# A change to a kernel

A Trainium2 kernel in raw Bass. Each change is traced through the code before it is run; then its result is given, and at the end why.

## The inputs

From the reference program:

~~~python
kernel_name = 'mk_conv_preact_d1_conv_nchw256_r2_ec796a'
_drawn_inputs = setup_inputs
def setup_inputs(seed: int=0):
    np.random.seed(seed)
    _w = jnp.asarray
    def _rec_inputs():
        import jax
        import jax.numpy as jnp
        _gk = jax.random.key(seed)
        x = -0.0002928 + 1 * jax.random.normal(jax.random.fold_in(_gk, 1), (4, 128, 32, 32), jnp.float32)
        return x
    x = _rec_inputs()
    def _L0_conv_setup():
        import jax, jax.numpy as jnp
        import numpy as np
        THRESHOLD = 10.0
        K = 24
        EPS = 1e-09
        BN_EPS = 1e-05
        key = jax.random.key(seed)
        k0, k1, k2, k3 = jax.random.split(key, 4)
        B, C, H, W = (4, 128, 32, 32)
        x = jax.random.normal(k0, (B, C, H, W), jnp.float32)
        fc_w = jax.random.normal(k1, (C, C), jnp.float32) * (1.0 / np.sqrt(C))
        fc_b = jax.random.normal(k2, (C,), jnp.float32) * 0.01
        dist_w = jax.random.normal(k3, (32, C), jnp.float32) * (1.0 / np.sqrt(C))
        bn_gamma = jnp.ones((C,), jnp.float32)
        bn_beta = jnp.zeros((C,), jnp.float32)
        return {'x': x, 'fc_w': fc_w, 'fc_b': fc_b, 'dist_w': dist_w, 'bn_gamma': bn_gamma, 'bn_beta': bn_beta}
    _L0_conv_all = _L0_conv_setup()
    _L0_conv_in = {k: v for k, v in _L0_conv_all.items() if k in ('fc_w', 'fc_b', 'dist_w', 'bn_gamma', 'bn_beta')}
    del _L0_conv_all
    return {'x': x, 'L0_conv_fc_w': _L0_conv_in['fc_w'], 'L0_conv_fc_b': _L0_conv_in['fc_b'], 'L0_conv_dist_w': _L0_conv_in['dist_w'], 'L0_conv_bn_gamma': _L0_conv_in['bn_gamma'], 'L0_conv_bn_beta': _L0_conv_in['bn_beta']}
def setup_inputs(seed=0):
    import zlib
    import numpy as np
    out = dict(_drawn_inputs(seed))
    spreads = {'L0_conv_bn_gamma': (1.0, 0.2), 'L0_conv_bn_beta': (0.0, 0.1)}
    factors = {}
    for name, (base, spread) in spreads.items():
        noise = np.random.default_rng([zlib.crc32(name.encode()), seed]).standard_normal(out[name].shape)
        drawn = base * np.exp(spread * noise) if base else spread * noise
        out[name] = jnp.asarray(drawn.astype(out[name].dtype))
    for name, factor in factors.items():
        out[name] = (out[name] * factor).astype(out[name].dtype)
    return out
~~~

## The kernel

This version passes the check below. Parts that the changes do not touch are left out, as marked.

~~~python
from contextlib import ExitStack
import concourse.bass as bass
from concourse import mybir
from concourse.alu_op_type import AluOpType as ALU
import numpy as np
ACT = mybir.ActivationFunctionType
AX = mybir.AxisListType
F32 = mybir.dt.float32
BF16 = mybir.dt.bfloat16
F32R = mybir.dt.float32r
I32 = mybir.dt.int32
P = 128
B, C, N, E = 4, 128, 1024, 32
TILES = N // P
ALL = B * TILES
HALF = N // 2
TH = TILES // 2
PIECES = 3
T_PIECES = 2
NEAREST = 24
CHUNK = 64
CHUNKS = N // CHUNK
GROUP = 4
GN_EPS, BN_EPS = 1e-5, 1e-5
assert GN_EPS == BN_EPS
KEYS = 10
HS = TILES
HTS = 5
NEAR = 18
SCALE_AT = {TILES + 5: 0, 2 * TILES + 5: 1, 3 * TILES + 3: 2}
THRS = 8
FLAGS = 3
XBUFS = 3
AHEAD = 4
SCALE_STEPS = {1: 4, 2: 4, 3: 3}
EMB_STEPS = {1: 1, 6: 2, 11: 3}
X_MIDDLE = {0: (0, 0), 1: (0, 1), 5: (1, 0), 6: (1, 1), 10: (2, 0), 13: (2, 1), 20: (3, 0), 21: (3, 1)}
X_LOW = {0: (0, 0), 1: (0, 1), 5: (1, 0), 6: (1, 1), 11: (2, 0), 14: (2, 1), 20: (3, 0), 21: (3, 1)}
WIDEN_STEPS = [{7: (0, 1), 8: (2, 3), 9: (4, 5), 11: (6,), 12: (7,)}] * 2 +\
    [{7: (0, 1), 8: (2, 3), 9: (4, 5), 10: (6,), 11: (7,)}, {6: (0, 1), 7: (2, 3)}]
X_STEPS = {3: [(1, 0)], 4: [(1, 1)], 8: [(2, 0)], 9: [(2, 1)], 18: [(3, 0), (3, 1)]}
X_DRAINS = {0: [(0, 0), (0, 1)], 4: [(1, 0)], 5: [(1, 1)], 9: [(2, 0)], 10: [(2, 1)], 18: [(3, 0), (3, 1)]}
T_BLOCKS = HALF // (C + 1)
T_BANKS = -(-TILES // T_BLOCKS)
ROWS = E + 2
SECOND = P // 2
TURN = 3 * E
LAST_IN = -float(np.nextafter(np.float32(100), np.float32(200))) / 2
FIRST_OUT = -float(np.nextafter(np.float32(-2 * LAST_IN), np.float32(200))) / 2
UNDER = P - 0.5
UNDER_BITS = int(np.float32(UNDER).view(np.int32))
STEEP = 2.0 ** 80
KEY_SCALE = float(np.nextafter(np.float32(1), np.float32(0))) * STEEP
SELF_NOISE = 2.0 ** -11
SELF_MOST = 49.0
LOWEST = -3.0e38
HIGHEST = -1.0e-20
C_GROUP, C_IDENT, C_SQ, C_LR = 0, P, 2 * P, 3 * P
C_ONE = C_LR + 4
C_END = C_ONE + 1
def constants():
    c = np.zeros((P, C_END), np.float32)
    c[:, C_GROUP:C_GROUP + P] = np.kron(np.eye(P // GROUP), np.full((GROUP, GROUP), 1.0 / GROUP))
    c[:, C_IDENT:C_IDENT + P] = np.eye(P)
    c[:, C_ONE] = 1.0
    for row in (0, SECOND):
        for copy in (0, SECOND):
            c[row:row + E, C_SQ + copy + E:C_SQ + copy + E + 2] = -0.5
        c[row:row + E, C_LR] = c[row:row + E, C_LR + 2] = 1.0
        c[row + E, C_LR + 1] = c[row + E + 1, C_LR] = 1.0
        c[row + E, C_LR + 2] = c[row + E + 1, C_LR + 3] = 1.0
    return c
def halves():
    return [(h, slice(h * HALF, (h + 1) * HALF)) for h in range(2)]
def build(nc, x, fc_wT, fc_b, dist_wide, gamma, beta, const, norm_rows, inv_rows, out):
    ctx = ExitStack()
    with ctx:
        def sb(name, shape, dt=F32):
            return ctx.enter_context(nc.sbuf_tensor(name, shape, dt))
        def ps(name, shape, dt=F32):
            return ctx.enter_context(nc.psum_tensor(name, shape, dt))
        def sem(name):
            return ctx.enter_context(nc.semaphore(name))
        x_sb = sb("x_sb", [P, B, N])
        xn = sb("xn", [P, B, N])
        y = xn
        cst = sb("cst", [P, C_END])
        wT = sb("wT", [P, C])
        dW = sb("dW", [P, P])
        gb = sb("gb", [P, 2])
        bias = sb("bias", [P, 1])
        ident_b = sb("ident_b", [P, P], BF16)
        gn_stats = sb("gn_stats", [P, B, 2, 6])
        gn_mv = sb("gn_mv", [P, B, 2])
        gn_dm = sb("gn_dm", [P, B])
        gn_q = sb("gn_q", [P, B])
        gn_nm = sb("gn_nm", [P, B])
        gn_sd = sb("gn_sd", [P, B])
        gn_rs = sb("gn_rs", [P, B])
        eps_col = sb("eps_col", [P, 1])
        minus_half = sb("minus_half", [P, 2])
        warm = sb("warm", [P, 1])
        filler = sb("filler", [P, HALF], BF16)
        esq = sb("esq", [P, HALF])
        left = sb("left", [P, 2, N])
        right = sb("right", [P, 2, HALF])
        nsq = sb("nsq", [P, B, TILES])
        vast = sb("vast", [P, TILES])
        noise = sb("noise", [P, B, TILES])
        x32 = sb("x32", [P, N])
        xr32 = sb("xr32", [P, N])
        xp = sb("xp", [P, XBUFS, TILES, PIECES * C + 1], BF16)
        key = sb("key", [P, KEYS, N])
        cand = sb("cand", [P, 2, CHUNKS, 8])
        cwork = sb("cwork", [P, 2, CHUNKS * 8 + 8])
        top = sb("top", [P, THRS, 3, 8])
        bound = sb("bound", [P, THRS])
        marks = sb("marks", [P, THRS], BF16)
        one_b = sb("one_b", [P, 1], BF16)
        most = sb("most", [P, 1])
        least = sb("least", [P, 1])
        work = sb("work", [P, N])
        H = sb("H", [P, HS, N], BF16)
        HT = sb("HT", [P, HTS, TILES, P], BF16)
        wide = sb("wide", [P, 2, TILES, HALF], F32R)
        cs = sb("cs", [P, B, TILES])
        rdv = sb("rdv", [P, B, TILES])
        inv = sb("inv", [P, 2, P])
        rde = sb("rde", [P, TILES])
        t32 = sb("t32", [P, N])
        tp = sb("tp", [P, T_PIECES, N], F32R)
        dvb = sb("dvb", [P, 2, N])
        prod = sb("prod", [P, 2, HALF])
        bn_st = sb("bn_st", [P, B * 2 + 1, 6])
        bn_mv = sb("bn_mv", [P, 2])
        centre = sb("centre", [P, 2])
        bn_s = sb("bn_s", [P, 4])
        pg = ps("pg", [P, 2, HALF])
        pt = ps("pt", [P, T_BANKS, HALF])
        po = ps("po", [P, 2, HALF])
        misc = ps("misc", [P, HALF])
        names = ("const_in d_in w_in x_in0 x_in1 x_in23 out_done setup ones_cols gstat gmean gdm gvar gsd gscale "
                 "xn0_ready xn_ready filled drained po_filled po_drained e_sq n_filled l_made r_made norm_out "
                 "x_hi x_cast x_res x_mid "
                 "x_lo limited signed marked flagged flag_read noise_made key_used h_ready h_used bank_summed t_scaled t_hi "
                 "t_lo widened widened_last gvar_in bn_var rdv_ready turned inv_copied rdv_out dvb_in spread dvb_made o_ready o_used y_ready step slow_step stats_done bn_sd "
                 "bn_affine silu_done summed filler_set").split()
        s = {n: sem("s_" + n) for n in names}
        norm_in = [sem(f"s_norm_in{b}") for b in range(B)]
        ht_in = [sem(f"s_ht_in{i}") for i in range(HTS)]
        def x_cols(b, t, q, wide=C):
            at = q * C + (q > 0)
            return xp[:, b % XBUFS, t, at:at + wide]
        T_GROUPS = [[(0, 3), (3, 1)], [(4, 2), (6, 2)]]
        def flag_at(g, n):
            row = g % FLAGS * (E)
            return misc[row:row + 1, 0:n]
        def least_at(g):
            row = g % FLAGS * (E)
            return least[row:row + 1, 0:1]
        g_sums = [misc, misc, pt[:, 0, :]]
        block = ctx.enter_context(nc.Block())
        first_pairs = [("key", 0, t) for t in range(AHEAD)]
        def pairs_of_step(b, t):
            got = []
            k = b * TILES + t + AHEAD
            if k < ALL:
                got.append(("key", k // TILES, k % TILES))
            if (B - 1, 0) in X_STEPS.get(b * TILES + t, []):
                got.append(("x", B - 1, 0))
            return got
        pair = {f: p for p, f in enumerate(first_pairs + [f for b in range(B) for t in range(TILES)
                                                           for f in pairs_of_step(b, t)])}
        po_pair = {("emb", 0): 0, ("x", 0): 1, ("emb", 1): 2, ("x", 1): 3, ("emb", 2): 4, ("x", 2): 5, ("emb", 3): 6}
        def x_bank(b, h):
            return (po if ("x", b) in po_pair else pg)[:, h, :]
        GATHER = {(b, t): (b - 1, 8) for b in range(1, B - 1) for t in (5, 6, 7)}
        GATHER.update({(2, 0): (0, 8), (B - 1, 3): (1, 8)})
        GATHER.update({(B - 1, 4): (B - 2, 12), (B - 1, 5): (B - 2, 12), (B - 1, 6): (B - 2, 8)})
        GROUPS = [(a, a + 1) for a in range(0, ALL - 6, 2)] + [(a,) for a in range(ALL - 6, ALL)]
        LEAD = {g[0]: i for i, g in enumerate(GROUPS)}
        TAIL_OF = {g[-1]: i for i, g in enumerate(GROUPS)}
        RELEASE = {k: [] for k in range(ALL + 1)}
# ... lines 184 to 190 left out
        SCATTER = {k: [] for k in range(ALL)}
        for a in range(0, ALL - 6, 2):
            step = a + (4 if a >= NEAR else 5)
            SCATTER[step] += [a]
            SCATTER[step if (a + 2) % TILES == 0 else step + 1] += [a + 1]
        SCATTER[ALL - 3] += [ALL - 6]
        SCATTER[ALL - 2] += [ALL - 5]
        SCATTER[ALL - 1] += [ALL - 4]
        WIDEN = {k: [] for k in range(ALL)}
# ... lines 200 to 203 left out
        def parts(b):
            return [(0, HALF), (HALF, 3 * HALF // 2), (3 * HALF // 2, N)] if b == B - 1 else [(0, HALF), (HALF, N)]
        def out_bank(b, i):
            a, z = parts(b)[i]
            return (pt if b == B - 1 else po)[:, i, 0:z - a]
        FIRST = [(0, HALF // 2), (HALF // 2, HALF), (HALF, N)]
        SILUS = [(b, a, z) for b in range(B) for a, z in (FIRST if b == 0 else parts(b) if b == B - 1 else [(0, N)])]
        SUMS = [(b, a, z) for b in range(B) for a, z in (FIRST if b == 0 else parts(b))]
        def silus_before(b, z):
            return 1 + [sb == b and sa < z <= sz for sb, sa, sz in SILUS].index(True)
        @block.sync
        def _(sp):
            sp.dma_start(x_sb[:, 0, 0:HALF], x[0, :, 0:HALF]).then_inc(s["x_in0"], 16)
            sp.dma_start(cst[:, :], const).then_inc(s["const_in"], 16)
            sp.wait_ge(s["x_in0"], 32)
            sp.dma_start(x_sb[:, 1, :], x[1]).then_inc(s["x_in1"], 16)
            sp.dma_start(x_sb[:, 2:B, :], x[2:B].rearrange("b c n -> c b n")).then_inc(s["x_in23"], 16)
            def norms_out(b):
                sp.wait_ge(s["r_made"], b + 1)
                sp.dma_start(norm_rows[b, :].rearrange("(h n) -> h n", h=2),
                             right[E:SECOND + E + 1:SECOND, b % 2, :]).then_inc(s["norm_out"], 16)
            def norms_in(b):
                sp.wait_ge(s["norm_out"], 16 * (b + 1))
                sp.dma_start(nsq[:, b, :], norm_rows[b, :].rearrange("(t p) -> p t", p=P),
                             allow_slow_non_contiguous=True).then_inc(norm_in[b], 16)
            def inverse_out(b):
                sp.wait_ge(s["inv_copied"], b + 1)
                sp.dma_start(inv_rows[b, :].rearrange("(t p) -> t p", p=P), inv[TURN:TURN + TILES, b % 2, :])\
                    .then_inc(s["rdv_out"], 16)
            def inverse_in(b):
                if b > 1:
                    sp.wait_ge(s["o_used"], 2 * (b - 1))
                sp.wait_ge(s["rdv_out"], 16 * (b + 1))
                sp.dma_start(dvb[:, b % 2, :], inv_rows[b:b + 1, :].to_broadcast([P, N])).then_inc(s["dvb_in"], 16)
            def transpose(b, t):
                k = b * TILES + t
                if k >= HTS:
                    sp.wait_ge(s["widened"], k - HTS + 1)
                sp.wait_ge(s["h_ready"], k + 1)
                sp.dma_start_transpose(HT[:, k % HTS, :, :], H[:, k % HS, :]).then_inc(ht_in[k % HTS], 16)
# ... lines 244 to 247 left out
            for b in range(B):
                for t in range(TILES):
# ... lines 250 to 252 left out
                    if b > 0 and t == 3:
                        inverse_in(b - 1)
                    for step, image in EMB_STEPS.items():
                        if image > 1 and b * TILES + t == step - 1:
                            norms_out(image)
                        if image > 1 and b * TILES + t == step:
                            norms_in(image)
            for i, (b, a, z) in enumerate(SUMS):
                sp.wait_ge(s["summed"], i + 1)
                sp.dma_start(out[b, :, a:z], y[:, b, a:z]).then_inc(s["out_done"], 16)
            sp.wait_ge(s["out_done"], 16 * len(SUMS))
        @block.tensor
        def _(pe):
            ident = cst[:, C_IDENT:C_IDENT + P]
            group = cst[:, C_GROUP:C_GROUP + P]
            sqsum = cst[:, C_SQ:C_SQ + P]
            def group_means(k, a, z):
                pe.wait_ge(s["gstat"], k + 1)
                pe.matmul(g_sums[k][:, 0:z - a], group, gn_mv[:, a:z, 0], start=True, stop=True).then_inc(s["gmean"], 1)
            def group_variances(k, a, z):
                pe.wait_ge(s["gdm"], k + 1)
                pe.matmul(g_sums[k][:, B:B + z - a], group, gn_q[:, a:z], start=True, stop=True).then_inc(s["gvar"], 1)
            def bank_free(p, h):
                if p > 0:
                    pe.wait_ge(s["drained"], 2 * (p - 1) + h + 1)
            def po_free(item, h):
                if po_pair[item] > 0:
                    pe.wait_ge(s["po_drained"], 2 * (po_pair[item] - 1) + h + 1)
            def embed(b):
                pe.wait_ge(s["d_in"], 16)
                if b > 0:
                    pe.wait_ge(s["xn_ready"], b)
# ... lines 285 to 293 left out
            def norms(b):
                pe.wait_ge(s["e_sq"], b + 1)
                for h in range(2):
                    for row, half in ((0, h), (SECOND, 1 - h)):
                        rows = slice(row, row + SECOND)
                        src = slice(half * SECOND, half * SECOND + E)
                        mm = pe.matmul(po[rows, h, :], sqsum[src, rows], esq[src, :], start=False, stop=True,
                                       skip_group_check=True)
                    mm.then_inc(s["n_filled"], 1)
            def fill_x(b, h):
                if b == 0:
                    pe.wait_ge(s["w_in"], 16 * 4)
                if ("x", b) in po_pair:
                    po_free(("x", b), h)
                else:
                    bank_free(pair["x", b, 0], h)
                for i in range(TH):
                    n = h * HALF + i * P
                    mm = pe.matmul(x_bank(b, h)[:, i * C:(i + 1) * C], xn[:, b, n:n + P], wT[:, :], start=True, stop=True,
                                   skip_group_check=True)
                mm.then_inc(s["po_filled" if ("x", b) in po_pair else "filled"], 1)
            def fill_key(b, t):
                p = pair["key", b, t]
                if t == 0:
                    pe.wait_ge(s["r_made"], b + 1)
                    pe.wait_ge(s["l_made"], 2 * b + 2)
                for h in range(2):
                    bank_free(p, h)
                    rows = slice(h * SECOND, (h + 1) * SECOND)
                    at = (t * P + h * HALF) % N
                    pe.matmul(pg[:, h, :], left[rows, b % 2, at:at + P], right[rows, b % 2, :],
                              start=True, stop=True).then_inc(s["filled"], 1)
            def flag(k):
                if k not in TAIL_OF:
                    return
                i = TAIL_OF[k]
                n = len(GROUPS[i])
                pe.wait_ge(s["marked"], i + 1)
                if i >= FLAGS:
                    pe.wait_ge(s["flag_read"], i - FLAGS + 1)
                a = GROUPS[i][0] % THRS
                pe.matmul(flag_at(i, n), one_b[:, :], marks[:, a:a + n], start=True, stop=True,
                          skip_group_check=True).then_inc(s["flagged"], 1)
            def scatter(k):
                b, t = divmod(k, TILES)
                if t == 0:
                    pe.wait_ge(s["x_lo"], 2 * (b + 1))
                    if b == 0:
                        pe.wait_ge(s["ones_cols"], 1)
                        pe.wait_ge(s["gvar_in"], 1)
                    if b > 0:
# ... lines 345 to 379 left out
            def turn_inverse(b):
                pe.wait_ge(s["rdv_ready"], b + 1)
                if b > 0:
                    pe.wait_ge(s["inv_copied"], b)
                pe.matmul(misc[TURN:TURN + TILES, 2 * TILES:2 * TILES + P], rdv[:, b, :], ident, start=True, stop=True,
                          skip_group_check=True).then_inc(s["turned"], 1)
            def spread_inverse(b):
                pe.wait_ge(s["rdv_ready"], b + 1)
                for h in range(2):
                    pe.wait_ge(s["drained"], 2 * (len(pair) - 1) + h + 1)
                    for i in range(TH):
                        t = h * TH + i
                        mm = pe.matmul(pg[:, h, i * P:(i + 1) * P], rdv[:, b, t:t + 1].to_broadcast([P, P]), ident,
                                       start=True, stop=True, skip_group_check=True)
                    mm.then_inc(s["spread"], 1)
            def keep_busy(n):
                for i in range(n):
                    pe.matmul(pt[:, 1, :], filler[:, 0:P], filler[:, :], start=True, stop=True,
                              skip_group_check=True)
            pe.wait_ge(s["filler_set"], 1)
            keep_busy(12)
            pe.wait_ge(s["const_in"], 16)
            group_means(0, 0, 1)
            keep_busy(2)
            group_variances(0, 0, 1)
            keep_busy(4)
            embed(0)
            norms(0)
            group_means(1, 1, 2)
            keep_busy(3)
            fill_key(0, 0)
            group_variances(1, 1, 2)
            fill_key(0, 1)
            fill_key(0, 2)
            fill_key(0, 3)
            for h in range(2):
                fill_x(0, h)
            group_means(2, 2, B)
            keep_busy(3)
            for b in range(B):
                for t in range(TILES):
                    k = b * TILES + t
                    if k + AHEAD < ALL:
                        fill_key((k + AHEAD) // TILES, (k + AHEAD) % TILES)
                    early = k >= ALL - 3
                    if early:
                        flag(k - 1)
                    for kk in SCATTER[k]:
                        scatter(kk)
                    if k in EMB_STEPS:
                        embed(EMB_STEPS[k])
                    if k - 1 in EMB_STEPS:
                        norms(EMB_STEPS[k - 1])
                    for bb, h in X_STEPS.get(k, []):
                        fill_x(bb, h)
                    if k == 1:
                        group_variances(2, 2, B)
                    if b > 0 and t == SCALE_STEPS[b]:
                        turn_inverse(b - 1)
                    if (b, t) in GATHER:
                        gather(*GATHER[b, t])
                    if k > 0 and not early:
                        flag(k - 1)
            flag(ALL - 1)
            scatter(ALL - 3)
            scatter(ALL - 2)
            scatter(ALL - 1)
            spread_inverse(B - 1)
            gather(B - 1, len(parts(B - 1)) * T_PIECES * TILES)
        @block.scalar
        def _(act):
            act.dma_start(x_sb[:, 0, HALF:N], x[0, :, HALF:N]).then_inc(s["x_in0"], 16)
            act.dma_start(dW[:, :], dist_wide).then_inc(s["d_in"], 16)
            act.dma_start(wT[:, :], fc_wT).then_inc(s["w_in"], 16)
            act.dma_start(bias[:, :], fc_b).then_inc(s["w_in"], 16)
            act.dma_start(gb[:, 0:1], gamma).then_inc(s["w_in"], 16)
            act.dma_start(gb[:, 1:2], beta).then_inc(s["w_in"], 16)
            act.wait_ge(s["setup"], 1)
            act.activation(warm[:, :], eps_col[:, :], ACT.Sqrt)
            def group_sd(k, a, z):
                act.wait_ge(s["gvar"], k + 1)
                act.activation(gn_sd[:, a:z], g_sums[k][:, B:B + z - a], ACT.Sqrt, bias=eps_col[:, :]).then_inc(s["gsd"], 1)
            def squares(b):
                act.wait_ge(s["po_filled"], 2 * po_pair["emb", b] + 1)
                act.activation(esq[:, :], po[:, 0, :], ACT.Square).then_inc(s["e_sq"], 1)
            def copy_left(b, h):
                act.wait_ge(s["n_filled"], 2 * b + h + 1)
                act.activation(left[:, b % 2, h * HALF:(h + 1) * HALF], po[:, h, :], ACT.Identity,
                               scale=cst[:, C_LR:C_LR + 1], bias=cst[:, C_LR + 1:C_LR + 2]).then_inc(s["l_made"], 1)
            def copy_right(b):
                if b > 1:
                    act.wait_ge(s["norm_out"], 16 * (b - 1))
                act.activation(right[:, b % 2, :], po[:, 0, :], ACT.Identity, scale=cst[:, C_LR + 2:C_LR + 3],
                               bias=cst[:, C_LR + 3:C_LR + 4]).then_inc(s["r_made"], 1)
            def operands(b, h):
                copy_left(b, h)
                if h == 0:
                    copy_right(b)
                    act.wait_ge(s["r_made"], b + 1)
                act.wait_ge(s["l_made"], 2 * b + h + 1)
                act.sem_inc(s["po_drained"], 1)
            def first_operands():
                copy_left(0, 1)
                act.wait_ge(s["r_made"], 1)
                copy_left(0, 0)
                act.wait_ge(s["l_made"], 2)
                for h in range(2):
                    act.sem_inc(s["po_drained"], 1)
            def drain_x(b, h):
                cols = slice(h * HALF, (h + 1) * HALF)
                if ("x", b) in po_pair:
                    act.wait_ge(s["po_filled"], 2 * po_pair["x", b] + h + 1)
                else:
                    act.wait_ge(s["filled"], 2 * pair["x", b, 0] + h + 1)
                if b > 0:
                    act.wait_ge(s["x_lo"], 2 * (b - 1) + h + 1)
                act.activation(x32[:, cols], x_bank(b, h), ACT.Copy).then_inc(s["x_hi"], 1)
                act.wait_ge(s["x_hi"], 2 * b + h + 1)
                act.sem_inc(s["po_drained" if ("x", b) in po_pair else "drained"], 1)
            def drain_key(b, t):
                p = pair["key", b, t]
                k = b * TILES + t
                for h, cols in halves():
                    act.wait_ge(s["filled"], 2 * p + h + 1)
                    if h == 0 and k >= KEYS:
                        act.wait_ge(s["key_used"], k - KEYS + 1)
                    act.activation(key[:, k % KEYS, cols], pg[:, h, :], ACT.Copy).then_inc(s["drained"], 1)
            def adjacency(k):
                b, t = divmod(k, TILES)
                act.wait_ge(s["limited"], k + 1)
                if k >= HS:
                    act.wait_ge(s["h_used"], k - HS + 1)
                    act.wait_ge(ht_in[(k - HS) % HTS], 16 * ((k - HS) // HTS + 1))
                act.activation(H[:, k % HS, :], key[:, k % KEYS, :], ACT.Sigmoid, scale=KEY_SCALE,
                               bias=bound[:, k % THRS:k % THRS + 1], accum_out=cs[:, b, t:t + 1]).then_inc(s["signed"], 1)
            def mark(k):
                if k not in TAIL_OF:
# ... lines 517 to 521 left out
                if g[0] == 0:
                    act.wait_ge(s["setup"], 5)
                if k >= THRS:
                    act.wait_ge(s["flagged"], [k - THRS in g for g in GROUPS].index(True) + 1)
                act.activation(marks[:, at:at + len(g)], cs[:, b, t:t + len(g)], ACT.Sigmoid, scale=-STEEP,
                               bias=most[:, :]).then_inc(s["marked"], 1)
            def t_high(b):
                if b > 0:
                    act.wait_ge(s["o_ready"], 2 * b)
                for h, cols in halves():
                    act.wait_ge(s["t_scaled"], 2 * b + h + 1)
                    act.activation(tp[:, 0, cols], t32[:, cols], ACT.Copy).then_inc(s["t_hi"], 1)
            def copy_inverse(b):
                if b > 1:
                    act.wait_ge(s["rdv_out"], 16 * (b - 1))
                act.wait_ge(s["turned"], b + 1)
                act.activation(inv[TURN:TURN + TILES, b % 2, :], misc[TURN:TURN + TILES, 2 * TILES:2 * TILES + P], ACT.Copy)\
                    .then_inc(s["inv_copied"], 1)
            def widen_last():
                act.wait_ge(ht_in[(ALL - 1) % HTS], 16 * ((ALL - 1) // HTS + 1))
                act.activation(wide[:, 1, TH:TILES, HALF - P:HALF], HT[:, (ALL - 1) % HTS, TH:TILES, :], ACT.Copy)\
                    .then_inc(s["widened_last"], 1)
            def spread_copy(b):
                for h, cols in halves():
                    act.wait_ge(s["spread"], h + 1)
                    act.activation(dvb[:, b % 2, cols], pg[:, h, :], ACT.Copy).then_inc(s["dvb_made"], 1)
            group_sd(0, 0, 1)
            squares(0)
            first_operands()
            drain_key(0, 0)
            group_sd(1, 1, 2)
            drain_key(0, 1)
            drain_key(0, 2)
            act.activation(warm[:, :], eps_col[:, :], ACT.Sigmoid)
            drain_key(0, 3)
            for b in range(B):
                for t in range(TILES):
                    k = b * TILES + t
                    if k > 0:
                        adjacency(k - 1)
                        mark(k - 1)
                    if b > 0 and t == SCALE_STEPS[b] + 1:
                        t_high(b - 1)
                    if k - 2 in EMB_STEPS:
                        operands(EMB_STEPS[k - 2], 1)
                    if b > 0 and t == SCALE_STEPS[b] + 1:
                        copy_inverse(b - 1)
                    if k + AHEAD < ALL:
                        drain_key((k + AHEAD) // TILES, (k + AHEAD) % TILES)
                    if k in EMB_STEPS:
                        squares(EMB_STEPS[k])
                    if k - 1 in EMB_STEPS:
                        operands(EMB_STEPS[k - 1], 0)
                    for bb, h in X_DRAINS.get(k, []):
                        drain_x(bb, h)
            adjacency(ALL - 1)
            mark(ALL - 1)
            t_high(B - 1)
            widen_last()
            spread_copy(B - 1)
            act.activation(warm[:, :], eps_col[:, :], ACT.Silu)
            act.wait_ge(s["bn_affine"], 2)
            for b, a, z in SILUS:
                act.activation(y[:, b, a:z], y[:, b, a:z], ACT.Silu, scale=bn_s[:, 2:3],
                               bias=bn_s[:, 3:4]).then_inc(s["silu_done"], 1)
        @block.gpsimd
        def _(pool):
            pool.memset(filler[:, :], 1.0).then_inc(s["filler_set"], 1)
            pool.memset(eps_col[:, :], GN_EPS).then_inc(s["setup"], 1)
            pool.memset(minus_half[:, :], -0.5).then_inc(s["setup"], 1)
            pool.memset(one_b[:, :], 1.0).then_inc(s["setup"], 1)
            pool.memset(cwork[:, 1, CHUNKS * 8:CHUNKS * 8 + 8], LAST_IN).then_inc(s["setup"], 1)
            pool.memset(most[:, :], (NEAREST + 0.5) * STEEP).then_inc(s["setup"], 1)
            def normalise(b):
                pool.tensor_scalar(xn[:, b, :], x_sb[:, b, :], gn_nm[:, b:b + 1], gn_rs[:, b:b + 1],
                                   ALU.add, ALU.mult).then_inc(s["xn_ready"], 1)
            def x_tiles(a, h):
                return a[:, h * HALF:(h + 1) * HALF].rearrange("p (t c) -> p t c", c=C)
            def x_piece(b, h, q):
                return x_cols(b, slice(h * TH, (h + 1) * TH), q)
            def x_middle(b, h):
                pool.wait_ge(s["x_hi"], 2 * b + h + 1)
                if b >= XBUFS:
                    pool.wait_ge(s["h_used"], TILES * (b - XBUFS + 1))
                pool.tensor_copy(x_piece(b, h, 0), x_tiles(x32, h)).then_inc(s["x_cast"], 1)
                pool.wait_ge(s["x_cast"], 2 * b + h + 1)
                pool.tensor_tensor(x_tiles(xr32, h), x_tiles(x32, h), x_piece(b, h, 0), ALU.subtract)\
                    .then_inc(s["x_res"], 1)
                pool.wait_ge(s["x_res"], 2 * b + h + 1)
                pool.tensor_copy(x_piece(b, h, 1), x_tiles(xr32, h)).then_inc(s["x_mid"], 1)
            def x_low(b, h):
                pool.wait_ge(s["x_mid"], 2 * b + h + 1)
                pool.tensor_tensor(x_piece(b, h, 2), x_tiles(xr32, h), x_piece(b, h, 1), ALU.subtract)\
                    .then_inc(s["x_lo"], 1)
            def t_low(b):
                for h, cols in halves():
                    pool.wait_ge(s["t_hi"], 2 * b + h + 1)
                    pool.tensor_tensor(tp[:, 1, cols], t32[:, cols], tp[:, 0, cols].bitcast(F32), ALU.subtract)\
                        .then_inc(s["t_lo"], 1)
            def widen(k):
                b, t = divmod(k, TILES)
                pool.wait_ge(ht_in[k % HTS], 16 * (k // HTS + 1))
                if b > 0 and t % TH == 0:
                    pool.wait_ge(s["o_ready"], 2 * (b - 1) + t // TH + 1)
                pool.tensor_copy(wide[:, t // TH, :, t % TH * P:(t % TH + 1) * P], HT[:, k % HTS, :, :]).then_inc(s["widened"], 1)
            def widen_last():
                pool.wait_ge(ht_in[(ALL - 1) % HTS], 16 * ((ALL - 1) // HTS + 1))
                pool.tensor_copy(wide[:, 1, 0:TH, HALF - P:HALF], HT[:, (ALL - 1) % HTS, 0:TH, :]).then_inc(s["widened_last"], 1)
            def residual(b, h):
                pool.wait_ge(s["o_used"], 2 * b + h + 1)
                pool.tensor_tensor(y[:, b, h * HALF:(h + 1) * HALF], prod[:, h, :], xn[:, b, h * HALF:(h + 1) * HALF],
                                   ALU.add).then_inc(s["y_ready"], 1)
            def group_inverse():
                pool.wait_ge(s["gvar_in"], 1)
                pool.wait_ge(s["setup"], 2)
                pool.tensor_tensor(gn_rs[:, 2:B], gn_sd[:, 2:B], minus_half[:, :], ALU.pow).then_inc(s["gscale"], 1)
            def self_noise(b):
                pool.wait_ge(norm_in[b], 16)
                if b > 0:
                    pool.wait_ge(s["noise_made"], 3 * b)
                pool.tensor_scalar(vast[:, :], nsq[:, b, :], -SELF_MOST / SELF_NOISE, LOWEST, ALU.is_lt, ALU.mult)\
                    .then_inc(s["noise_made"], 1)
                pool.tensor_scalar(noise[:, b, :], nsq[:, b, :], SELF_NOISE, HIGHEST, ALU.mult, ALU.min)\
                    .then_inc(s["noise_made"], 1)
                pool.wait_ge(s["noise_made"], 3 * b + 2)
                pool.tensor_tensor(noise[:, b, :], noise[:, b, :], vast[:, :], ALU.add).then_inc(s["noise_made"], 1)
            self_noise(0)
            pool.wait_ge(s["gscale"], 2)
            pool.wait_ge(s["x_in1"], 16)
            normalise(1)
            pool.wait_ge(s["const_in"], 16)
            pool.tensor_copy(ident_b[:, :], cst[:, C_IDENT:C_IDENT + P]).then_inc(s["setup"], 1)
            for b in range(B):
                for t in range(TILES):
                    k = b * TILES + t
                    if k in X_MIDDLE:
                        x_middle(*X_MIDDLE[k])
                    if k in X_LOW:
                        x_low(*X_LOW[k])
                    if k == 3:
                        group_inverse()
                        pool.wait_ge(s["gscale"], 3)
                        pool.wait_ge(s["x_in23"], 16)
                        normalise(2)
                    if k == 7:
                        normalise(3)
                    if t == TILES - 2 and b + 1 < B:
                        self_noise(b + 1)
                    if b > 0 and t == SCALE_STEPS[b] + 1:
                        t_low(b - 1)
                    for kk in WIDEN[k]:
                        widen(kk)
                    if b > 1 and t in (5, 6):
                        residual(b - 2, t - 5)
            widen(ALL - 2)
            for h in range(2):
                residual(B - 2, h)
            widen_last()
            pool.wait_ge(s["bn_var"], 1)
            pool.tensor_tensor(bn_s[:, 1:2], bn_s[:, 0:1], minus_half[:, 0:1], ALU.pow).then_inc(s["bn_sd"], 1)
        @block.vector
        def _(dve):
            chain = [0]
            def signal(ins):
                chain[0] += 1
                ins.then_inc(s["step"], 1)
                return chain[0]
            def link(ins):
                dve.wait_ge(s["step"], signal(ins))
            def group_stats(a, z):
                for b in range(a, z):
                    for h in range(2):
                        ins = dve.bn_stats(gn_stats[:, b, h, :], x_sb[:, b, h * HALF:(h + 1) * HALF])
                return signal(ins)
            def group_moments(a, z):
                for b in range(a, z):
                    ins = dve.bn_aggr(gn_mv[:, b, :], gn_stats[:, b, :, :])
                ins.then_inc(s["gstat"], 1)
            def group_scale(k, a, z):
                dve.wait_ge(s["gmean"], k + 1)
                moved = signal(dve.tensor_tensor(gn_dm[:, a:z], gn_mv[:, a:z, 0], g_sums[k][:, 0:z - a], ALU.subtract))
                signal(dve.tensor_scalar(gn_nm[:, a:z], g_sums[k][:, 0:z - a], -1.0, None, ALU.mult))
                dve.wait_ge(s["step"], moved)
                for b in range(a, z):
                    ins = dve.scalar_tensor_tensor(gn_q[:, b:b + 1], gn_dm[:, b:b + 1], gn_dm[:, b:b + 1],
                                                   gn_mv[:, b:b + 1, 1], ALU.mult, ALU.add)
                ins.then_inc(s["gdm"], 1)
            def group_inverse(k, a, z):
                dve.wait_ge(s["gsd"], k + 1)
                dve.reciprocal(gn_rs[:, a:z], gn_sd[:, a:z]).then_inc(s["gscale"], 1)
            def candidates(k, chunks):
                if 0 in chunks:
                    dve.wait_ge(s["drained"], 2 * pair["key", k // TILES, k % TILES] + (1 if k == 0 else 2))
                for c in chunks:
                    if k == 0 and c == CHUNKS // 2:
                        dve.wait_ge(s["drained"], 2 * pair["key", 0, 0] + 2)
                    ins = dve.max(cand[:, k % 2, c, :], key[:, k % KEYS, c * CHUNK:(c + 1) * CHUNK])
                if CHUNKS - 1 in chunks:
                    signal(ins)
            def search(k):
                def ahead(first, end):
                    if k + 1 < ALL:
                        candidates(k + 1, range(first, end))
                src = cand[:, k % 2, :, :].rearrange("p c e -> p (c e)")
                if k == 0:
                    dve.wait_ge(s["setup"], 4)
                dve.wait_ge(s["step"], chain[0])
                for r in range(2):
                    found = signal(dve.max(top[:, k % THRS, r, :], src))
                    ahead(4 * r, 4 * r + 2)
                    dve.wait_ge(s["step"], found)
                    replaced = signal(dve.match_replace(cwork[:, r, 0:CHUNKS * 8], top[:, k % THRS, r, :], src, 2 * FIRST_OUT))
                    ahead(4 * r + 2, 4 * r + 4)
                    dve.wait_ge(s["step"], replaced)
                    src = cwork[:, r, 0:CHUNKS * 8]
                found = signal(dve.max(top[:, k % THRS, 2, :], cwork[:, 1, :]))
                ahead(8, 10)
                dve.wait_ge(s["step"], found)
                limit(k)
                if k in SCALE_AT:
                    scale_t(SCALE_AT[k])
                for g in RELEASE[k]:
                    read_flag(g)
                ahead(10, CHUNKS)
            def limit(k):
                b, t = divmod(k, TILES)
                if t == 0:
                    dve.wait_ge(s["noise_made"], 3 * (b + 1))
                if k >= THRS:
                    dve.wait_ge(s["signed"], k - THRS + 1)
                dve.tensor_scalar(bound[:, k % THRS:k % THRS + 1], top[:, k % THRS, 2, 7:8], noise[:, b, t:t + 1], -STEEP,
                                  ALU.min, ALU.mult).then_inc(s["limited"], 1)
            def read_flag(g):
                i = LEAD[g[0]]
                dve.wait_ge(s["flagged"], i + 1)
                if len(g) == 2:
                    both = flag_at(i, 2)
                    ins = dve.tensor_scalar(least_at(i), both[:, 0:1], both[:, 1:2], None, ALU.min)
                else:
                    ins = dve.tensor_copy(least_at(i), flag_at(i, 1))
                ins.then_inc(s["flag_read"], 1)
            def release(g):
                i = LEAD[g[0]]
                dve.wait_ge(s["flag_read"], i + 1)
                under = dve.value_load(least_at(i).bitcast(I32))
                with dve.If(under < UNDER_BITS):
                    for k in g:
                        pick(k)
                with dve.Else():
                    dve.nop()
                dve.sem_inc(s["h_ready"], len(g))
                dve.sem_inc(s["key_used"], len(g))
            def pick(k):
# ... lines 775 to 777 left out
                def then(ins):
                    steps[0] += 1
                    ins.then_inc(s["slow_step"], 1)
                    dve.wait_ge(s["slow_step"], steps[0])
                then(dve.tensor_scalar(keyc, keyc, 0.0, FIRST_OUT, ALU.min, ALU.max))
                src = keyc
                for r in range(3):
                    then(dve.max(top[:, k % THRS, r, :], src))
                    then(dve.match_replace(work[:, :], top[:, k % THRS, r, :], src, FIRST_OUT))
                    src = work[:, :]
                then(dve.tensor_tensor(H[:, k % HS, :], keyc, work[:, :], ALU.is_gt))
                blk = H[:, k % HS, t * P:(t + 1) * P]
                then(dve.tensor_tensor(blk, blk, ident_b[:, :], ALU.max))
                then(dve.tensor_reduce(cs[:, b, t:t + 1], H[:, k % HS, :], AX.X, ALU.add))
                dve.sem_clear(s["slow_step"])
            def inverse_de(first, end):
                for bank in range(first // T_BLOCKS, -(-end // T_BLOCKS)):
                    n = min(T_BLOCKS, TILES - bank * T_BLOCKS)
                    ins = dve.reciprocal(rde[:, bank * T_BLOCKS:bank * T_BLOCKS + n], pt[:, bank, C:n * (C + 1):C + 1])
                link(ins)
            def scale_blocks(j, n):
                blocks = pt[:, j // T_BLOCKS, j % T_BLOCKS * (C + 1):(j % T_BLOCKS + n) * (C + 1)]
                return dve.tensor_tensor(t32[:, j * C:(j + n) * C].rearrange("p (j c) -> p j c", c=C),
                                         blocks.rearrange("p (j c) -> p j c", c=C + 1)[:, :, 0:C],
                                         rde[:, j:j + n].unsqueeze(2).to_broadcast([P, n, C]), ALU.mult)
            def scale_t(b):
                if b > 0:
# ... lines 805 to 817 left out
            def split_last_t(b):
                for h, cols in halves():
                    dve.wait_ge(s["t_hi"], 2 * b + h + 1)
                    dve.tensor_tensor(tp[:, 1, cols], t32[:, cols], tp[:, 0, cols].bitcast(F32), ALU.subtract)\
                        .then_inc(s["t_lo"], 1)
            def invert_dv(b):
                dve.reciprocal(rdv[:, b, :], cs[:, b, :]).then_inc(s["rdv_ready"], 1)
            def out_part(b, i):
                a, z = parts(b)[i]
                dve.wait_ge(s["o_ready"], 2 * b + i + 1)
                if b > 0:
                    dve.wait_ge(s["y_ready"], 2 * (b - 1) + a // HALF + 1)
                if b < B - 1:
                    dve.wait_ge(s["dvb_in"], 16 * (b + 1))
                else:
                    dve.wait_ge(s["dvb_made"], a // HALF + 1)
                dve.tensor_tensor(prod[:, a // HALF, a % HALF:a % HALF + z - a],
                                  out_bank(b, i), dvb[:, b % 2, a:z], ALU.mult)\
                    .then_inc(s["o_used"], 1)
            def y_stats(b, h):
                dve.wait_ge(s["y_ready"], 2 * b + h + 1)
                return dve.bn_stats(bn_st[:, 2 * b + h, :], y[:, b, h * HALF:(h + 1) * HALF])
            dve.memset(xp[:, :, :, C:C + 1], 1.0).then_inc(s["ones_cols"], 1)
            dve.wait_ge(s["x_in0"], 32)
            dve.wait_ge(s["step"], group_stats(0, 1))
            group_moments(0, 1)
            group_scale(0, 0, 1)
            group_inverse(0, 0, 1)
            dve.wait_ge(s["gscale"], 1)
            for h, cols in halves():
                dve.tensor_scalar(xn[:, 0, cols], x_sb[:, 0, cols], gn_nm[:, 0:1], gn_rs[:, 0:1], ALU.add, ALU.mult)\
                    .then_inc(s["xn0_ready"], 1)
            dve.wait_ge(s["x_in1"], 16)
            dve.wait_ge(s["step"], group_stats(1, 2))
            group_moments(1, 2)
            dve.wait_ge(s["n_filled"], 1)
            dve.tensor_scalar(right[:, 0, :], po[:, 0, :], cst[:, C_LR + 2:C_LR + 3], cst[:, C_LR + 3:C_LR + 4],
                              ALU.mult, ALU.add).then_inc(s["r_made"], 1)
            group_scale(1, 1, 2)
            dve.wait_ge(s["x_in23"], 16)
            group_stats(2, 3)
            candidates(0, range(CHUNKS))
            group_inverse(1, 1, 2)
            dve.wait_ge(s["step"], group_stats(3, B))
            group_moments(2, B)
            for b in range(B):
                for t in range(TILES):
                    k = b * TILES + t
                    search(k)
                    if k == 0:
                        group_scale(2, 2, B)
                    if k == 2:
                        dve.wait_ge(s["gvar"], 3)
                        dve.tensor_scalar(gn_sd[:, 2:B], g_sums[2][:, B:B + 2], GN_EPS, None, ALU.add).then_inc(s["gvar_in"], 1)
                    for g in RELEASE[k]:
                        release(g)
                    if b > 0 and t == SCALE_STEPS[b] - 1:
                        invert_dv(b - 1)
                    if b > 1 and t == 2:
                        out_part(b - 2, 0)
                    if b > 1 and t == (4 if b == B - 1 else 3):
                        out_part(b - 2, 1)
            for g in RELEASE[ALL]:
                read_flag(g)
                release(g)
            invert_dv(B - 1)
            out_part(B - 2, 0)
            scale_t(B - 1)
            split_last_t(B - 1)
            out_part(B - 2, 1)
            for b in range(B - 1):
                for h in range(2):
                    y_stats(b, h)
            for i, (a, z) in enumerate(parts(B - 1)):
                out_part(B - 1, i)
                dve.wait_ge(s["o_used"], 2 * (B - 1) + i + 1)
                link(dve.tensor_tensor(y[:, B - 1, a:z], prod[:, a // HALF, a % HALF:a % HALF + z - a],
                                       xn[:, B - 1, a:z], ALU.add))
                ins = dve.bn_stats(bn_st[:, 2 * (B - 1) + i, :], y[:, B - 1, a:z])
            link(ins)
            dve.bn_aggr(bn_mv[:, :], bn_st[:, :, :]).then_inc(s["stats_done"], 1)
            dve.wait_ge(s["w_in"], 16 * 4)
            dve.wait_ge(s["stats_done"], 1)
            dve.tensor_scalar(bn_s[:, 0:1], bn_mv[:, 1:2], BN_EPS, None, ALU.add).then_inc(s["bn_var"], 1)
            link(dve.tensor_tensor(centre[:, 0:1], bn_mv[:, 0:1], bias[:, :], ALU.add))
            link(dve.tensor_tensor(centre[:, 1:2], bias[:, :], centre[:, 0:1], ALU.subtract))
            link(dve.tensor_tensor(centre[:, 0:1], centre[:, 1:2], gb[:, 0:1], ALU.mult))
            dve.wait_ge(s["bn_sd"], 1)
            dve.tensor_tensor(bn_s[:, 2:3], bn_s[:, 1:2], gb[:, 0:1], ALU.mult).then_inc(s["bn_affine"], 1)
            dve.scalar_tensor_tensor(bn_s[:, 3:4], centre[:, 0:1], bn_s[:, 1:2], gb[:, 1:2], ALU.mult, ALU.add)\
                .then_inc(s["bn_affine"], 1)
            for b, a, z in SUMS:
                dve.wait_ge(s["silu_done"], silus_before(b, z))
                dve.tensor_tensor(y[:, b, a:z], y[:, b, a:z], x_sb[:, b, a:z], ALU.add).then_inc(s["summed"], 1)
def kernel(x, L0_conv_fc_w, L0_conv_fc_b, L0_conv_dist_w, L0_conv_bn_gamma, L0_conv_bn_beta):
    import concourse.bacc as bacc
# ... lines 914 to 927 left out
    args = [nc.dram_tensor(k, a.shape, mybir.dt.from_np(a.dtype), kind="ExternalInput").ap()
            for k, a in arrays.items()]
    out = nc.dram_tensor("out", (B, C, N), F32, kind="ExternalOutput").ap()
    norm_rows = nc.dram_tensor("norm_rows", (B, N), F32, kind="Internal").ap()
    inv_rows = nc.dram_tensor("inv_rows", (B, N), F32, kind="Internal").ap()
# ... lines 933 to 936 left out
~~~

## The check

Each version is built for the chip and then run in the instruction-level simulator with its race detector on. The run must end, and the outputs must be finite and agree with the reference within bounds. A version can fail by a data race, a semaphore race, a deadlock, NaN or inf, wrong values, a read of memory that it has not written, or a refusal by the build. The simulator fills memory that was never written with NaN and refuses most reads of bytes that still belong to an earlier tile.

## Change 1, to the kernel above

~~~diff
--- before.py
+++ after.py
@@ -92,6 +92,8 @@
         ident_b = sb("ident_b", [P, P], BF16)
         gn_stats = sb("gn_stats", [P, B, 2, 6])
         gn_mv = sb("gn_mv", [P, B, 2])
+        own_sum = sb("own_sum", [P, 2])
+        own_nm = sb("own_nm", [P, 1])
         gn_dm = sb("gn_dm", [P, B])
         gn_q = sb("gn_q", [P, B])
         gn_nm = sb("gn_nm", [P, B])
@@ -139,7 +141,7 @@
         pt = ps("pt", [P, T_BANKS, HALF])
         po = ps("po", [P, 2, HALF])
         misc = ps("misc", [P, HALF])
-        names = ("const_in d_in w_in x_in0 x_in1 x_in23 out_done setup ones_cols gstat gmean gdm gvar gsd gscale "
+        names = ("const_in d_in w_in x_in0 x_in1 x_in23 out_done setup ones_cols gstat own_stat own_sum gmean gdm gvar gsd gscale "
                  "xn0_ready xn_ready filled drained po_filled po_drained e_sq n_filled l_made r_made norm_out "
                  "x_hi x_cast x_res x_mid "
                  "x_lo limited signed marked flagged flag_read noise_made key_used h_ready h_used bank_summed t_scaled t_hi "
@@ -414,8 +416,6 @@
             fill_key(0, 3)
             for h in range(2):
                 fill_x(0, h)
-            group_means(2, 2, B)
-            keep_busy(3)
             for b in range(B):
                 for t in range(TILES):
                     k = b * TILES + t
@@ -433,6 +433,9 @@
                     for bb, h in X_STEPS.get(k, []):
                         fill_x(bb, h)
                     if k == 1:
+                        pe.wait_ge(s["own_stat"], 3)
+                        group_means(2, 2, B)
+                    if k == 2:
                         group_variances(2, 2, B)
                     if b > 0 and t == SCALE_STEPS[b]:
                         turn_inverse(b - 1)
@@ -554,6 +557,8 @@
             drain_key(0, 2)
             act.activation(warm[:, :], eps_col[:, :], ACT.Sigmoid)
             drain_key(0, 3)
+            act.wait_ge(s["x_in23"], 16)
+            act.activation(work[:, :], x_sb[:, B - 1, :], ACT.Copy, accum_out=own_sum[:, 0:1]).then_inc(s["own_sum"], 1)
             for b in range(B):
                 for t in range(TILES):
                     k = b * TILES + t
@@ -568,6 +573,11 @@
                         copy_inverse(b - 1)
                     if k + AHEAD < ALL:
                         drain_key((k + AHEAD) // TILES, (k + AHEAD) % TILES)
+                    if k == 0:
+                        act.wait_ge(s["own_stat"], 1)
+                        act.wait_ge(s["own_sum"], 1)
+                        act.activation(work[:, :], x_sb[:, B - 1, :], ACT.Square, bias=own_nm[:, :],
+                                       accum_out=own_sum[:, 1:2]).then_inc(s["own_sum"], 1)
                     if k in EMB_STEPS:
                         squares(EMB_STEPS[k])
                     if k - 1 in EMB_STEPS:
@@ -645,12 +655,21 @@
                     .then_inc(s["noise_made"], 1)
                 pool.wait_ge(s["noise_made"], 3 * b + 2)
                 pool.tensor_tensor(noise[:, b, :], noise[:, b, :], vast[:, :], ALU.add).then_inc(s["noise_made"], 1)
+            def own_mean(b):
+                pool.wait_ge(s["own_sum"], 1)
+                pool.tensor_scalar(own_nm[:, :], own_sum[:, 0:1], -1.0 / N, None, ALU.mult).then_inc(s["own_stat"], 1)
+                pool.tensor_scalar(gn_mv[:, b, 0:1], own_sum[:, 0:1], 1.0 / N, None, ALU.mult).then_inc(s["own_stat"], 1)
+            def own_variance(b):
+                pool.wait_ge(s["own_sum"], 2)
+                pool.tensor_scalar(gn_mv[:, b, 1:2], own_sum[:, 1:2], 1.0 / N, None, ALU.mult).then_inc(s["own_stat"], 1)
             self_noise(0)
             pool.wait_ge(s["gscale"], 2)
             pool.wait_ge(s["x_in1"], 16)
             normalise(1)
             pool.wait_ge(s["const_in"], 16)
             pool.tensor_copy(ident_b[:, :], cst[:, C_IDENT:C_IDENT + P]).then_inc(s["setup"], 1)
+            own_mean(B - 1)
+            own_variance(B - 1)
             for b in range(B):
                 for t in range(TILES):
                     k = b * TILES + t
@@ -658,7 +677,7 @@
                         x_middle(*X_MIDDLE[k])
                     if k in X_LOW:
                         x_low(*X_LOW[k])
-                    if k == 3:
+                    if k == 4:
                         group_inverse()
                         pool.wait_ge(s["gscale"], 3)
                         pool.wait_ge(s["x_in23"], 16)
@@ -855,18 +874,18 @@
                               ALU.mult, ALU.add).then_inc(s["r_made"], 1)
             group_scale(1, 1, 2)
             dve.wait_ge(s["x_in23"], 16)
-            group_stats(2, 3)
+            third_stats = group_stats(2, 3)
             candidates(0, range(CHUNKS))
             group_inverse(1, 1, 2)
-            dve.wait_ge(s["step"], group_stats(3, B))
-            group_moments(2, B)
+            dve.wait_ge(s["step"], third_stats)
+            group_moments(2, 3)
             for b in range(B):
                 for t in range(TILES):
                     k = b * TILES + t
                     search(k)
-                    if k == 0:
+                    if k == 2:
                         group_scale(2, 2, B)
-                    if k == 2:
+                    if k == 3:
                         dve.wait_ge(s["gvar"], 3)
                         dve.tensor_scalar(gn_sd[:, 2:B], g_sums[2][:, B:B + 2], GN_EPS, None, ALU.add).then_inc(s["gvar_in"], 1)
                     for g in RELEASE[k]:
~~~

### Trace

1. Hunks in order.
 - New SBUF `own_sum` [P,2] and `own_nm` [P,1], both F32.
 - New semaphores `own_stat` and `own_sum`.
 - PE: `group_means(2, 2, B)` and `keep_busy(3)` leave the prologue. The means go to k=1 behind `own_stat` >= 3, and `group_variances(2, 2, B)` goes from k=1 to k=2; both write `pt[:, 0, :]`.
 - ACT: a Copy of image 3 with `accum_out=own_sum[:, 0:1]` before the loop, and a Square with `accum_out=own_sum[:, 1:2]` at k=0. Both dump into `work`.
 - Pool: `own_mean(3)` and `own_variance(3)` write `own_nm` and `gn_mv[:, 3, 0:2]`. `group_inverse` and `normalise(2)` move from k=3 to k=4.
 - DVE: stats and moments only for image 2; `group_scale(2, 2, B)` moves from k=0 to k=2, and the `gvar_in` block from k=2 to k=3.

2. Space. The large tensors bring the old SBUF total near 208 KiB, so it is summed in bytes per partition. Through `right` it is 51,296; through `key` 119,216; through `HT` 152,874; `wide` makes 185,642; through `prod` 211,530; the end 211,778. The new tensors add 8+4, giving 211,790 against about 208 KiB, before any padding. Even 32 bytes of rounding on each small tensor takes only several hundred bytes of the about 1,200 left. PSUM is unchanged.

3. Does the new arithmetic give the same moments? `own_nm` = -sum/1024 and `gn_mv[:, 3, 0]` = sum/1024. Square computes (x + own_nm)^2, and its sum/1024 is the population variance, the quantity `bn_aggr` gives. `N` is 1024, and `x_sb[:, B - 1, :]` has 1024 elements. `adjacency` uses `accum_out` on a `cs` column that nothing initialises, so the output is a fresh sum. The `own_sum` columns need no memset. Values agree.

4. Operand legality. ACT reads SBUF and takes `own_nm` as a [P,1] bias, as `copy_left` does with `cst`. Pool touches only SBUF: `own_sum`, `own_nm`, `gn_mv`. No GpSimd operand is in PSUM, which the Trainium skill's PSUM page forbids. Copy and Square already run on ACT, in `drain_key` and `squares`.

5. Who writes before each read?
 - Copy: `act.wait_ge(s["x_in23"], 16)` precedes it, and the single DMA into `x_sb[:, 2:B, :]` adds 16.
 - `own_mean`: waits `own_sum` >= 1, the Copy's increment.
 - Square: waits `own_stat` >= 1, the increment attached to the `own_nm` write, and `own_sum` >= 1, which also orders its overwrite of `work`.
 - `own_variance`: waits `own_sum` >= 2.
 - The PE waits for `own_stat` = 3 (two from `own_mean`, one from `own_variance`) and, inside `group_means`, `gstat` >= 3.
 `gstat` reaches 3 at `group_moments(2, 3)`, which follows `third_stats`. `gn_stats[:, 3]` is now never written, but `range(2, 3)` never reads it.

6. Could `own_stat` >= 1 be met by the wrong increment? Both `own_mean` instructions come from Pool. The order relied on is between two Pool completions whose shares run on the same cores: each core finishes its share of the first before starting the second (the Trainium skill's GPSIMD page), and completion needs all eight cores. So the second cannot complete before the first. The page's stale-read warning concerns Pool reading another core's partitions; here everything is per partition. No semaphore race.

7. DVE reads of `gn_mv[:, 3, :]` in `group_scale(2, 2, B)` have no direct wait on Pool. They sit behind `gmean` >= 3, which the matmul increments after its `own_stat` >= 3 wait. The column-1 write is the third increment, so it is covered too.

8. Is `work` shared? `pick` on DVE writes it. `pick` sits in `release`, behind `flag_read`, then `flagged`, then `marked`. ACT issues `mark(1)` at k=2, behind the Square at k=0; the PSUM page gives ScalarE's queue as strict FIFO, and the Square's completion is also covered separately: Pool waits `own_sum` >= 2, then increments `own_stat` to 3, which the PE waits for at k=1 before `flag(1)` at k=2. That chain orders Square before `pick`. Closed.

9. PSUM bank `pt[:, 0, :]`. The means write cols 0:2 at PE k=1; DVE reads them after search(2). The variance matmul writes cols 2*2..5 only after `gdm` >= 3, issued behind those reads; the `gn_nm` read carries its own `step` increment but the later `gdm` instruction on the same DVE queue completes after it. DVE reads the variances at k=3 after `gvar` >= 3. The first `scatter` is at `SCATTER[5]` and waits `gvar_in` >= 1. Prologue `keep_busy` uses `pt[:, 1, :]`. No bank conflict.

10. Waiting cycles, first trips.
 - Pool reaches `own_mean` after `gscale` >= 2, which needs DVE `group_inverse(1, 1, 2)` and ACT `group_sd(1)`, both before the Copy.
 - ACT k=0: `drain_key(0, 4)` needs PE k=0, whose `fill_key(0, 4)` needs pair 3 drained, done before the Copy. Then the Square, then `drain_x(0, ...)`.
 - Pool's loop starts with `x_middle(0, 0)`, needing `x_hi`, after the Square. No cycle.
 - PE k=1: `embed(1)` needs `xn_ready` 1 and `po_drained` from `drain_x(0)`; then the means.
 - PE k=2: `fill_key(0, 6)`, `norms(1)`, then variances wait on `gdm` 3 from DVE after search(2). Search(2) needs `candidates(3)`, already drained.

11. Does search(2) itself need something after the PE's k=2 variances? Its `read_flag` for `RELEASE[2]` would need `flag(1)`, which stands after `group_variances` at PE k=2. If group (0,1) were in `RELEASE[2]`, DVE and PE would block each other. The lines filling `RELEASE` are left out. The printed constants (pair scattered at a+5 or a+4, ten key slots) permit a release at step 3, but do not prove it. This remains open.

12. Later steps. DVE k=3 waits `gvar` 3 from PE k=2, fine. Pool k=4 then gets `gvar_in`, and `normalise(2)` supplies `xn_ready` 2 for `embed(2)` at PE k=6. `normalise(3)` at k=7 serves `embed(3)` at 11. Pool k=0..3 waits on nothing from these. `gn_nm` and `gn_sd` for images 2 and 3 precede `gvar_in` on DVE. A middle trip (k=16) and the last (k=31) contain no changed line.

13. Weighing. Data, counts, space and banks close. The one possible fault is the step 11 cycle, dependent on unprinted `RELEASE` lines. The riskiest new access is Pool's write of `gn_mv[:, 3, :]`, read by PE and DVE; `pe.wait_ge(s["own_stat"], 3)` closes it. The forecast is a pass, with deadlock as the alternative.

Verdict before the run: it passes the check (chance of passing: 82 in 100).

### Result

The version passed the check. It also gave the right result on a Trainium2 chip.

## Why change 1 passed

A near version failed with a data race:

~~~text
RaceCondition: Single-core race (core 0)
READ(gn_stats) without proper synchronization with prior op WRITE(gn_stats) which is DVE instruction #18, but this READ is only synchronized with DVE instructions through #17.
Prior Instruction I-2225 : DVE BNStats wait:S[s_x_in23]>=16 out=[dt.float32@gn_stats_set+24:[[48, 128], [1, 6]]] in=[dt.float32@x_sb_set+2048:[[4096, 128], [1, 512]]] 
Current Instruction I-2247 : DVE BNStatsAggregate out=[dt.float32@gn_mv_set+4:[[8, 128], [1, 2]]] in=[dt.float32@gn_stats_set+24:[[48, 128], [1, 12]]]  update:S[s_gstat]++1
~~~

From that version to this one:

~~~diff
--- before.py
+++ after.py
@@ -875,7 +875,8 @@
             group_scale(1, 1, 2)
             dve.wait_ge(s["x_in23"], 16)
-            group_stats(2, 3)
+            third_stats = group_stats(2, 3)
             candidates(0, range(CHUNKS))
             group_inverse(1, 1, 2)
+            dve.wait_ge(s["step"], third_stats)
             group_moments(2, 3)
             for b in range(B):
~~~

The easiest place to break was the pair of DVE instructions on `gn_stats[:, 2]`. The old line `dve.wait_ge(s["step"], group_stats(3, B))` covered images 2 and 3. With image 3's statistics moved to ACT and Pool, that line goes, and image 2 needs a wait of its own.

The version has it: `third_stats = group_stats(2, 3)` keeps the signal number, which counts to 7 (1, then 2 and 3, then 4, then 5 and 6, then 7), and `dve.wait_ge(s["step"], third_stats)` stands before `group_moments(2, 3)`.

The near version drops that wait. Its message names `I-2225`, a BNStats writing `gn_stats_set+24` (image 2, first half: 2 × 12 = 24), and `I-2247`, the BNStatsAggregate, synchronized only through #17 while the write is #18.

The rule, from the message, is that a DVE read of a DVE result needs a wait or an explicit drain, even with other DVE work between. The Trainium skill's VectorE page says the DRAIN does not make such a read safe, but also that one intervening DVE op removed the stale read in its measurements. Here `candidates(0, range(CHUNKS))` and `group_inverse(1, 1, 2)` intervene, so the checker is stricter there. The near version on a chip: not run.

The trace in hindsight. The pass rested on steps 5 to 9, which close the waits on `own_sum`, `own_stat`, `gmean` and bank `pt[:, 0, :]`. Step 5 says the moments follow `third_stats`, but does not quote its wait or ask what happens without it; step 13 ranks `gn_mv[:, 3, :]` as riskiest instead.

Step 10 is false in "both before the Copy": only `group_sd(1, 1, 2)` precedes the Copy on ACT. DVE's `group_inverse(1, 1, 2)` has no order with it; it does not need it either, so the conclusion of no cycle stands.

Step 2's total recounts to 211,790 bytes. Step 11 rested on unprinted `RELEASE` lines; the pass settles that its feared cycle does not occur.

To carry over. When part of a batched DVE statistic moves to another engine and takes its wait along, check that each remaining bn_stats result still has a `step` wait before its bn_aggr, even with other DVE work between.
